# A change to a kernel

A Trainium2 kernel in raw Bass. Each change is traced through the code before it is run; then its result is given, and at the end why.

## The inputs

The reference program's inputs, by name, type and shape:

~~~text
x: float32 [128, 32, 256]
cond_2048: float32 [128, 256]
L0_cond_W_ih: float32 [256, 768]
L0_cond_W_hh: float32 [256, 768]
L0_cond_b_ih: float32 [768]
L0_cond_b_hh: float32 [768]
L1_cond_ada_w: float32 [256, 1536]
L1_cond_ada_b: float32 [1536]
L1_cond_qkv_w: float32 [256, 6144]
L1_cond_qkv_b: float32 [6144]
L1_cond_out_w: float32 [2048, 256]
L1_cond_out_b: float32 [256]
L1_cond_ffn_w1: float32 [256, 1024]
L1_cond_ffn_b1: float32 [1024]
L1_cond_ffn_w2: float32 [1024, 256]
L1_cond_ffn_b2: float32 [256]
L2_cond_W_emb: float32 [256, 512]
L2_cond_b_emb: float32 [512]
L2_cond_g_norm: float32 [256]
L2_cond_W_qkv: float32 [256, 768]
L2_cond_g_q: float32 [16]
L2_cond_g_k: float32 [16]
L2_cond_W_out: float32 [256, 256]
L3_cond_coupling: float32 [256, 256]
L3_cond_bias: float32 [256]
~~~

## The kernel

This version passes the check below. Parts that the changes do not touch are left out, as marked.

~~~python
from contextlib import ExitStack
import concourse.bass as bass
from concourse import mybir
ALU = mybir.AluOpType
ACT = mybir.ActivationFunctionType
F32 = mybir.dt.float32
F32R = mybir.dt.float32r
AX_X = mybir.AxisListType.X
B, T, D = 128, 32, 256
P = 128
C = D // P
LOT_B = 16
LOTS = B // LOT_B
LOT = LOT_B * T
G = LOT // P
GB = P // T
H = 16
DH1 = 128
DH2 = D // H
# ... lines 20 to 22 left out
MLP = 4 * D
HC = P // DH2
# ... lines 25 to 38 left out
    def __init__(self, sem, per=0):
        self.sem, self.per = sem, per
    def at(self, turn, k):
        return turn * self.per + k
class Chain:
    def __init__(self, eng, sem):
        self.eng, self.sem, self.base, self.k = eng, sem, 0, 0
    def start(self, base):
        self.base, self.k = base, 0
    def link(self, ins):
        ins.then_inc(self.sem, 1)
        self.k += 1
        self.eng.wait_ge(self.sem, self.base + self.k)
# ... lines 52 to 88 left out
class Ring:
    def __init__(self, fills, banks, filled, emptied, lead=0, only=None):
        self.fills, self.banks, self.filled_sem, self.emptied_sem = fills, banks, filled, emptied
        self.only = only
# ... lines 93 to 97 left out
        self.ahead = {w: sum(f[2] == w for f in first) for w in ("act", "dve")}
# ... lines 99 to 107 left out
    def emptied(self, turn, name, i):
        return (0 if self.only is not None else turn * self.per[self.who[(name, i)]]) + (self.nth[(name, i)] + self.ahead[self.who[(name, i)]])
# ... lines 110 to 114 left out
    def wait_free(self, eng, turn, name, i):
# ... lines 116 to 119 left out
        elif self.only is None:
            mine = self.bank(name, i)
            before = [f[:2] for f in self.fills if self.bank(*f[:2]) is mine]
            self.wait_emptied(eng, turn - 1, *before[-1])
        return self.bank(name, i)
CHAIN1, CHAIN2 = 20, 23
def build(nc, A, out):
    with ExitStack() as ctx:
        def sb(name, shape, dt=F32):
            return ctx.enter_context(nc.sbuf_tensor(name, shape, dt))
        def sem(name, per=0):
            return Signal(ctx.enter_context(nc.semaphore(name)), per)
        bank = [ctx.enter_context(nc.psum_tensor(f"bank{i}", [P, 512], F32)) for i in range(8)]
        y_bank = bank[4:6]
        x_feat = sb("x_feat", [P, C, T, B])
        w_ring = sb("w_ring", [P, 2, UNIT, 2, PIECE], F32R)
        xm_high, xm_low = sb("xm_high", [P, C, LOT], F32R), sb("xm_low", [P, C, LOT], F32R)
        w_out = sb("w_out", [P, H, D])
        w_f1 = sb("w_f1", [P, C, MLP])
        w_f2 = sb("w_f2", [P, MLP // P, D])
        w_qkv2 = sb("w_qkv2", [P, C, 3 * D])
        w_out2 = sb("w_out2", [P, C, D])
        mod = sb("mod", [P, 16, B])
        col = sb("col", [P, N_ROWS])
        bsum = sb("bsum", [P, 4])
        ident = sb("ident", [P, P])
        k_mask = sb("k_mask", [P, HC])
        minus_half = sb("minus_half", [P, 2 * H])
# ... lines 148 to 154 stand in the diff
        condT = kept[:, C * D:].rearrange("p (c b) -> p c b", c=C)
        x_rows = view("x_rows", 0, T * D).rearrange("p (t d) -> p t d", t=T)
        ada_w = view("ada_w", 16384, 3072).rearrange("p (c n) -> p c n", c=C)
        w_emb = view("w_emb", 19456, 1024).rearrange("p (c n) -> p c n", c=C)
        coup_rows = view("coup_rows", 20480, 512).rearrange("p (c n) -> p c n", c=C)
        w_ih = view("w_ih", 11520, 1536).rearrange("p (c n) -> p c n", c=C)
# ... lines 161 to 167 stand in the diff
        one_z = view("one_z", 1024, 256).rearrange("p (c b) -> p c b", c=C)
        z_h = view("z_h", 1280, 256).rearrange("p (c b) -> p c b", c=C)
        pre_n = view("pre_n", 1536, 256).rearrange("p (c b) -> p c b", c=C)
        cand = view("cand", 1792, 256).rearrange("p (c b) -> p c b", c=C)
        plain = [view("plain0", 2048, PIECES // 2 * PIECE), view("plain1", 14592, PIECES // 2 * PIECE)]
# ... lines 173 to 192 left out
        q2T = view("q2T", 15872, 512).rearrange("p (s c n) -> p s c n", s=2, c=C)
        prob2 = view("prob2", 16384, 512)
        qk_sq = prob2
        k_wide = view("k_wide", 16896, 2048).rearrange("p (c b h t) -> p c b h t", c=C, b=GB, h=HC)
        V_WIDE = 18944
# ... lines 198 to 207 stand in the diff
        stats = sb("stats", [P, G, 6])
        mean_var = sb("mean_var", [P, G, 2])
        spread = sb("spread", [P, G])
        rstd = sb("rstd", [P, G])
        stats3, mean_var3, spread3, rstd3 = (sb(n, s) for n, s in (("stats3", [P, G, 6]), ("mean_var3", [P, G, 2]), ("spread3", [P, G]), ("rstd3", [P, G])))
# ... lines 213 to 243 left out
        exp_ready, probT_ready = sem("exp_ready", QUADS), sem("probT_ready", QUADS)
        exp2_ready, probT2_ready = sem("exp2_ready", G), sem("probT2_ready", G)
        oT_used, y_ready, yT_ready = sem("oT_used", QUADS - 1), sem("y_ready", 2), sem("yT_ready", 4)
        doubled = sem("doubled", 1)
# ... lines 248 to 254 stand in the diff
        q_rise_ready, q_rise3_ready, q_twice3_ready, q_part3_ready = (
            sem(n, 1) for n in ("q_rise_ready", "q_rise3_ready", "q_twice3_ready", "q_part3_ready"))
        p_rise_ready, p_rise3_ready, p_twice3_ready, p_part3_ready, p_raw_ready = (
            sem(n, 1) for n in ("p_rise_ready", "p_rise3_ready", "p_twice3_ready", "p_part3_ready", "p_raw_ready"))
        q_raw_ready, minus_ready = sem("q_raw_ready", C), sem("minus_ready")
        outT_ready, turned, out_ready, out_sent, rows_free = sem("outT_ready", 1), sem("turned", 1), sem("out_ready", 1), sem("out_sent", 16), sem("rows_free", 1)
# ... lines 261 to 267 left out
        kept_rows = nc.dram_tensor("kept_rows", (P, C * (D + B)), F32).ap()
# ... lines 269 to 280 left out
        def _(sp):
# ... lines 282 to 287 left out
            for name, arg in (("g_q", "L2_cond_g_q"), ("g_k", "L2_cond_g_k")):
                src = A[arg].rearrange("(a o d) -> a o d", a=1, o=1).to_broadcast([1, HC, DH2])
                sp.dma_start(row(name).rearrange("a (h d) -> a h d", d=DH2), src).then_inc(rows_in.sem, 16)
# ... lines 291 to 313 left out
            for par in range(2):
                sp.sem_inc(split_sent[par].sem, 16)
            def unit(q):
                sp.dma_start(w_ring[:, q % 2, :, :, :].bitcast(F32), w_parts[:, q * UNIT:(q + 1) * UNIT, :, :]).then_inc(unit_in[q % 2].sem, 16)
            for half in range(2):
                with sp.Fori(0, PIECES // 4) as i:
                    for par in range(2):
                        t = 2 * i + (half * (PIECES // 2) + par)
                        sp.wait_ge(low_split.sem, low_split.at(t, 1))
                        sp.dma_start(w_parts[:, bass.ds(t, 1), :, :].rearrange("p t a n -> p (t a) n"), split_out[:, par, :, :].bitcast(F32))\
                          .then_inc(split_sent[par].sem, 16)
                for par in range(2):
                    sp.wait_ge(split_sent[par].sem, split_sent[par].at((half + 1) * (PIECES // 4), 16))
# ... lines 327 to 342 left out
            with sp.Fori(0, T) as t:
                sp.wait_ge(out_ready.sem, out_ready.at(t, 1))
                sp.dma_start(out[:, bass.ds(t, 1), :].rearrange("b t d -> b (t d)"), out_rows).then_inc(out_sent.sem, 16)
# ... lines 346 to 349 left out
        def _(pool):
            pool.memset(ident[:, :], 0.0).then_inc(ident_step.sem, 1)
            pool.memset(k_mask[:, :], 1.0).then_inc(ident_step.sem, 1)
            pool.memset(minus_half[:, :], -0.5).then_inc(ident_step.sem, 1)
            pool.wait_ge(ident_step.sem, 3)
            pool.affine_select(out=k_mask[:, :], in_=k_mask[:, :], compare_op=ALU.is_ge, fill=0.0,
                               base=0, pattern=[[-DH2, HC]], channel_multiplier=1).then_inc(ident_step.sem, 1)
            pool.wait_ge(ident_step.sem, 4)
            pool.affine_select(out=k_mask[:, :], in_=k_mask[:, :], compare_op=ALU.is_ge, fill=0.0,
                               base=DH2 - 1, pattern=[[DH2, HC]], channel_multiplier=-1).then_inc(consts.sem, 1)
            pool.affine_select(out=ident[:, :], in_=ident[:, :], compare_op=ALU.not_equal, fill=1.0,
                               base=0, pattern=[[-1, P]], channel_multiplier=1).then_inc(consts.sem, 1)
            pool.sem_inc(x_added.sem, 2)
            def add_state(t, par):
                pool.wait_ge(h_ready.sem, h_ready.at(t, 4))
                xt = x_feat[:, :, bass.ds(t, 1), :].rearrange("p c t b -> p c (t b)")
                pool.tensor_tensor(xt, xt, h_buf[:, 1 - par], ALU.add).then_inc(x_added.sem, 1)
            def take_wait(k):
                pool.tensor_tensor(pool_tick[:, k:k + 1], minus_half[:, 0:1], minus_half[:, 0:1], ALU.add)
            def split(t, turn, par, half, k):
                w = plain[half][:, bass.ds(k * PIECE, PIECE)]
                pool.wait_ge(split_sent[par].sem, split_sent[par].at(turn, 16))
                take_wait(0)
                pool.tensor_tensor(split_out[:, par, 0, :], w, no_low, ALU.subtract).then_inc(high_split.sem, 1)
                pool.wait_ge(high_split.sem, high_split.at(t, 1))
                take_wait(1)
                pool.tensor_tensor(split_out[:, par, 1, :], w, split_out[:, par, 0, :].bitcast(F32), ALU.subtract).then_inc(low_split.sem, 1)
            with pool.Fori(0, (T - PIECES) // 2) as i:
                for par in range(2):
                    add_state(i * 2 + par, par)
# ... lines 380 to 382 left out
            for half in range(2):
                with pool.Fori(0, PIECES // 4) as i:
                    for par in range(2):
                        add_state(i * 2 + (half * (PIECES // 2) + T - PIECES + par), par)
                        split(i * 2 + (half * (PIECES // 2) + par), i + half * (PIECES // 4), par, half, i * 2 + par)
            pool.wait_ge(x_added.sem, T + 2)
            def power(src, dst, dst_ready):
                n = src.shape[1]
                pool.tensor_tensor(dst, src, minus_half[:, 0:n], ALU.pow).then_inc(dst_ready.sem, 1)
# ... lines 392 to 394 left out
            def lot(s, r, ahead):
# ... lines 396 to 407 left out
                if ahead is not None:
                    lead_in(ahead)
            lead_in(0)
            for par in range(2):
                pool.wait_ge(split_sent[par].sem, split_sent[par].at(PIECES // 2, 16))
# ... lines 413 to 420 left out
            def sum_out(t):
                pool.wait_ge(q_ready.sem, q_ready.at(t, 4 * C + C))
                xt = x_feat[:, :, bass.ds(t, 1), :].rearrange("p c t b -> p c (t b)")
                pool.tensor_tensor(net["outT"], xt, q_of[0], ALU.add).then_inc(outT_ready.sem, 1)
            def rest(t, i):
                pool.wait_ge(p_fall_ready.sem, p_fall_ready.at(t, i + 1))
                pool.tensor_tensor(net["p_rest"], net["p_fall"], p_of[0] if i < 3 else net["p_part3"], ALU.add).then_inc(p_rest_ready.sem, 1)
            def net_step(t, before):
                rest(t, 0)
                if before is not None:
                    sum_out(before)
                rest(t, 1)
                pool.tensor_tensor(net["p_rise"], p_of[1], p_of[0], ALU.subtract).then_inc(p_rise_ready.sem, 1)
                pool.wait_ge(q_ready.sem, q_ready.at(t, C + C))
                pool.tensor_tensor(net["q_rise"], q_of[1], q_of[0], ALU.subtract).then_inc(q_rise_ready.sem, 1)
                rest(t, 2)
                pool.wait_ge(p_rise3_ready.sem, p_rise3_ready.at(t, 1))
                pool.wait_ge(p_twice3_ready.sem, p_twice3_ready.at(t, 1))
                pool.tensor_tensor(net["p_part3"], net["p_rise3"], net["p_twice3"], ALU.add).then_inc(p_part3_ready.sem, 1)
                pool.wait_ge(p_part3_ready.sem, p_part3_ready.at(t, 1))
                rest(t, 3)
                pool.wait_ge(q_rise3_ready.sem, q_rise3_ready.at(t, 1))
                pool.wait_ge(q_twice3_ready.sem, q_twice3_ready.at(t, 1))
                pool.tensor_tensor(net["q_part3"], net["q_rise3"], net["q_twice3"], ALU.add).then_inc(q_part3_ready.sem, 1)
            net_step(0, None)
            with pool.Fori(0, T // 2 - 1) as i:
                net_step(2 * i + 1, 2 * i)
                net_step(2 * i + 2, 2 * i + 1)
            net_step(T - 1, T - 2)
            sum_out(T - 1)
        def set_fill(pe, name):
            at = order.index(name)
            if at >= 8:
                before = order[at - 8]
                pe.wait_ge({"act": set_act, "dve": set_dve}[set_who[before]].sem, set_emptied[before])
            return set_bank[name]
        @block.tensor
        def _(pe):
            mm = pe.matmul
# ... lines 460 to 463 left out
            for c in range(C):
                pe.transpose(ps[:, c * P:(c + 1) * P], cond[:, c * P:(c + 1) * P], ident[:, :])
            pe.transpose(ps[:, 256:256 + N_ROWS], rows[0:N_ROWS, :], ident[0:N_ROWS, 0:N_ROWS]).then_inc(set_filled.sem, 1)
            pe.wait_ge(coup_in.sem, 16)
            ps = set_fill(pe, "coup")
            for c in range(C):
                for j in range(C):
                    last = pe.transpose(ps[:, c * D + j * P:c * D + (j + 1) * P], coup_rows[:, j, c * P:(c + 1) * P], ident[:, :])
            last.then_inc(set_filled.sem, 1)
            for i in range(X_PAIRS):
# ... lines 474 to 476 left out
                for tt in range(2):
                    for c in range(C):
                        last = pe.transpose(ps[:, (c * 2 + tt) * P:(c * 2 + tt + 1) * P], x_rows[:, 2 * i + tt, c * P:(c + 1) * P], ident[:, :])
# ... lines 480 to 482 left out
            for j in range(16):
                if j % 4 == 0:
                    ps = set_fill(pe, f"mod{j // 4}")
                for c in range(C):
                    w = ada_w[:, c, j * P:(j + 1) * P] if j < 12 else w_emb[:, c, (j - 12) * P:(j - 11) * P]
                    last = mm(ps[:, (j % 4) * B:(j % 4 + 1) * B], w, condT[:, c, :], start=(c == 0), stop=(c == C - 1))
# ... lines 489 to 501 left out
            def gru_hidden(par, t):
                pe.wait_ge(h_ready.sem, h_ready.at(t, 2))
                for k, j0 in ((0, 0), (3, 4), (1, 2)):
                    for c in range(C):
                        for j in range(2):
                            last = mm(bank[4 * par + k][:, j * B:(j + 1) * B], w_hh[:, c, (j0 + j) * P:(j0 + j + 1) * P], h_buf[:, par, c, :],
                                      start=(k == 3 and j == 0 and c == 0), stop=(j == 1 and c == 1), skip_group_check=True)
# ... lines 509 to 524 left out
            def to_tokens(ring, s, name, src, ready, turn, before):
                for c in range(C):
                    pe.wait_ge(ready.sem, ready.at(turn, before + c + 1))
                    for j in range(2):
                        ps = begin(ring, s, name, j) if c == 0 else ring.bank(name, j)
                        for gg in range(2):
                            last = pe.transpose(ps[:, gg * D + c * P:gg * D + (c + 1) * P], src[:, c, (2 * j + gg) * P:(2 * j + gg + 1) * P], ident[:, :])
                        if c == C - 1:
                            last.then_inc(ring.filled_sem, 1)
            def to_features(ring, s, name, src, ready=None, turn=None, before=0):
                for g in range(G):
                    if ready is not None:
                        pe.wait_ge(ready.sem, ready.at(turn, before + g + 1))
                    for c in range(C):
                        ps = begin(ring, s, name, c) if g == 0 else ring.bank(name, c)
                        last = pe.transpose(ps[:, g * P:(g + 1) * P], src[:, g, c * P:(c + 1) * P], ident[:, :])
                        if g == G - 1:
                            last.then_inc(ring.filled_sem, 1)
            def project_split(ps, wide, narrow):
                last_pass = (C - 1, 1, 0)
                for c in range(C):
                    for n, w in ((0, 0), (0, 1), (1, 0)):
                        last = mm(ps[:, :], narrow(c, n), wide(c, w), start=((c, n, w) == (0, 0, 0)), stop=((c, n, w) == last_pass))
# ... lines 548 to 550 left out
            def project(s, name, i, w):
                ps = begin(ring1, s, name, i)
                for c in range(C):
                    last = mm(ps[:, :], w[:, c, :], xm[:, c, :], start=(c == 0), stop=(c == C - 1))
# ... lines 555 to 565 left out
            def scores(s, q):
                ring1.wait_emptied(pe, s, "k", QUAD * q + QUAD - 1)
                ps = begin(ring1, s, "s", q)
                for g in range(G):
                    for h in range(QUAD):
                        for b in range(GB):
                            tok = slice(g * P + b * T, g * P + (b + 1) * T)
                            at_col = (g * QUAD + h) * T
                            last = mm(ps[b * T:(b + 1) * T, at_col:at_col + T], qT[:, h, tok], kT[:, h, tok], start=True, stop=True)
                last.then_inc(ring1.filled_sem, 1)
            def attend(s, q):
                pe.wait_ge(probT_ready.sem, probT_ready.at(s, q + 1))
                ring1.wait_emptied(pe, s, "v", G * q + G - 1)
                for h in range(QUAD):
                    ps = begin(ring1, s, "o", QUAD * q + h)
                    for g in range(G):
                        last = mm(ps[:, g * P:(g + 1) * P], v_tok[:, g, h * DH1:(h + 1) * DH1], probT[:, g * QUAD + h, :], start=True, stop=True)
                    last.then_inc(ring1.filled_sem, 1)
            def project_out(s, q):
                for h in range(QUAD):
                    ring1.wait_emptied(pe, s, "o", QUAD * q + h)
                    for c in range(C):
                        last = mm(y_bank[c][:, :], w_out[:, QUAD * q + h, c * P:(c + 1) * P], oT[:, h, :],
                                  start=(q == 0 and h == 0), stop=(q == QUADS - 1 and h == QUAD - 1))
                last.then_inc((oT_used if q < QUADS - 1 else y_ready).sem, 1)
            def mlp(s, ahead):
                pe.wait_ge(mod_ready.sem, mod_ready.at(s, C + 1))
                first = []
                for m in range(2):
                    first.append(begin(ring1, s, "h", m))
                    mm(first[m][:, :], w_f1[:, 0, m * P:(m + 1) * P], xm[:, 0, :], start=True, stop=False)
                pe.wait_ge(mod_ready.sem, mod_ready.at(s, 2 * C))
                for m in range(MLP // P):
                    if m < 2:
                        mm(first[m][:, :], w_f1[:, 1, m * P:(m + 1) * P], xm[:, 1, :], start=False, stop=True).then_inc(ring1.filled_sem, 1)
                    else:
                        project(s, "h", m, w_f1[:, :, m * P:(m + 1) * P])
                if ahead is not None:
                    lead_tokens(ahead)
                for m in range(MLP // P):
                    ring1.wait_emptied(pe, s, "h", m)
                    for c in range(C):
                        last = mm(y_bank[c][:, :], w_f2[:, m, c * P:(c + 1) * P], hT[:, m, :], start=(m == 0), stop=(m == MLP // P - 1))
                    if m == 3 and ahead is not None:
                        lead_features(ahead)
# ... lines 611 to 615 left out
            def project2(r):
                for g in range(G):
                    ps = begin(ring_of(r), r, "qk", g)
                    for c in range(C):
                        last = mm(ps[:, :], xm3[:, c, g * P:(g + 1) * P], w_qkv2[:, c, 0:2 * D], start=(c == 0), stop=(c == C - 1))
                    last.then_inc(ring_of(r).filled_sem, 1)
            def turn2(r, g):
                pe.wait_ge(qkn_ready.sem, qkn_ready.at(r, g + 1))
                ps = begin(ring_of(r), r, "t", g)
                for k in range(4):
                    last = pe.transpose(ps[:, k * P:(k + 1) * P], qk2[:, g, k * P:(k + 1) * P], ident[:, :])
                last.then_inc(ring_of(r).filled_sem, 1)
            def values2(r, g):
                ps = begin(ring_of(r), r, "v", g)
                for c in range(C):
                    last = mm(ps[:, 0:D], xm3[:, c, g * P:(g + 1) * P], w_qkv2[:, c, 2 * D:3 * D], start=(c == 0), stop=(c == C - 1))
                last.then_inc(ring_of(r).filled_sem, 1)
            def scores2(r, g):
                ring_of(r).wait_emptied(pe, r, "t", g)
                ps = begin(ring_of(r), r, "s", g)
                for c in range(C):
                    for b in range(GB):
                        last = mm(ps[b * T:(b + 1) * T, c * D:(c + 1) * D], q2T[:, g % 2, c, b * T:(b + 1) * T],
                                  k_wide[:, c, b, :, :].rearrange("p h t -> p (h t)"), start=True, stop=True)
                last.then_inc(ring_of(r).filled_sem, 1)
            def attend2(r, g, chunks=range(C)):
                for c in chunks:
# ... lines 643 to 648 left out
                    for k in range(2):
                        for pair in range(HC // 2):
                            h = c * HC + 2 * pair + k
                            last = mm(ps[pair * T:(pair + 1) * T, c * P:(c + 1) * P], v_wide[:, h, :], probT[:, h, :],
                                      start=(k == 0), stop=(k == 1), skip_group_check=True)
                last.then_inc(ring_of(r).filled_sem, 1) if C - 1 in chunks else None
            def project_out2(r, g):
                ring_of(r).wait_emptied(pe, r, "o", g)
                ps = begin(ring_of(r), r, "w", g)
                for c in range(C):
                    last = mm(ps[:, 0:D], o2T[:, c, :], w_out2[:, c, :], start=(c == 0), stop=(c == C - 1))
# ... lines 660 to 663 left out
            def lot(s, r, ahead):
# ... lines 665 to 733 left out
                if s is not None:
                    mlp(s, ahead)
# ... lines 736 to 741 left out
            lot(None, LOTS - 1, None)
            ring3.wait_emptied(pe, LOTS - 1, "xo", 1)
            def turn_out(t):
                pe.wait_ge(outT_ready.sem, outT_ready.at(t, 1))
# ... lines 746 to 760 stand in the diff
                    for k in range(C):
                        pe.wait_ge(tanh_ready.sem, tanh_ready.at(t, C * i + k + 1))
                        for j in range(C):
                            last = mm(pair[j][:, 0:B], coupT[:, k, j * P:(j + 1) * P], net["tanh"][:, k, :], start=False, stop=(k == C - 1), skip_group_check=True)
                            if k == C - 1:
                                last.then_inc(coupled.sem, 1)
                    if i == 1 and before is not None:
# ... lines 768 to 778 stand in the diff
            def filled_set(name):
                act.wait_ge(set_filled.sem, set_ord[name])
                return set_bank[name]
            for i in range(1, X_PAIRS, 2):
                ps = filled_set(f"x{i}")
                act.activation(x_feat[:, :, 2 * i:2 * i + 2, :], ps[:, :].rearrange("p (c t b) -> p c t b", c=C, t=2), ACT.Copy).then_inc(set_act.sem, 1)
            act.wait_ge(set_dve.sem, SET_DVE)
            with act.Fori(0, T // 2) as i:
                for par in range(2):
                    t = i * 2 + par
                    act.wait_ge(gates_ready.sem, gates_ready.at(t, 1))
                    for c in range(C):
                        act.activation(gate_r[:, c, :], bank[4 * par][:, c * B:(c + 1) * B], ACT.Sigmoid, bias=bsum[:, c:c + 1]).then_inc(r_ready.sem, 1)
                    act.wait_ge(gates_ready.sem, gates_ready.at(t, 3))
                    for c in range(C):
                        act.activation(gate_z[:, c, :], bank[4 * par + 1][:, c * B:(c + 1) * B], ACT.Sigmoid, bias=bsum[:, 2 + c:3 + c]).then_inc(z_ready.sem, 1)
                    for c in range(C):
                        act.wait_ge(pre_ready.sem, pre_ready.at(t, c + 1))
                        act.activation(cand[:, c, :], pre_n[:, c, :], ACT.Tanh).then_inc(n_ready.sem, 1)
                        if c == 0:
                            act.wait_ge(z_ready.sem, z_ready.at(t, 2))
                            act.activation(one_z, gate_z, ACT.Copy, scale=-1.0, bias=1.0).then_inc(one_z_ready.sem, 1)
# ... lines 801 to 805 left out
            def stage(s):
                if not isinstance(s, int) or s > 0:
                    act.wait_ge(ring1.filled_sem, ring1.filled(s - 1, "m2", 1))
                    act.activation(tick[:, 3:4], minus_half[:, 0:1], ACT.Copy)
                for c in range(C):
                    act.activation(x_lot[:, c, :].rearrange("p (b t) -> p b t", t=T),
                                   x_feat[:, c, :, bass.ds(s * LOT_B, LOT_B)].rearrange("p t b -> p b t"), ACT.Copy).then_inc(staged.sem, 1)
            def lead(s):
                if not isinstance(s, int) or s > 0:
                    act.wait_ge(doubled.sem, doubled.at(s - 1, 1))
                for j in range(2):
                    empty(ring1, s - 1, "xin", j, x0_tok[:, 2 * j:2 * j + 2, :].rearrange("p g d -> p (g d)"), 512, ACT.Copy)
                for c in range(C):
                    act.wait_ge(xm_ready.sem, xm_ready.at(s, c + 1))
                    act.activation(xm_high[:, c, :], xm_sum[:, c, :], ACT.Copy).then_inc(xm_high_ready.sem, 1)
            def q_and_k(s, q):
                if q > 0:
                    ring1.wait_filled(act, s, "s", q - 1)
                for h in range(QUAD * q, QUAD * q + QUAD):
                    for name, dst, k in (("q", qT, h), ("k", kT, H + h)):
                        empty(ring1, s, name, h, dst[:, h % QUAD, :], 512, ACT.Identity, bias=column("qkv_b", k))
            def values(s, q):
                for g in range(G):
                    empty(ring1, s, "v", G * q + g, v_tok[:, g, :], 512, ACT.Copy)
# ... lines 830 to 832 left out
            def outputs(s, q):
                if q > 0:
                    act.wait_ge(oT_used.sem, oT_used.at(s, q))
                for h in range(QUAD * q, QUAD * q + QUAD):
                    empty(ring1, s, "o", h, oT[:, h % QUAD, :], 512, ACT.Identity, bias=column("qkv_b", 2 * H + h))
            def project2(r):
                for g in range(G):
                    empty(ring_of(r), r, "qk", g, qk2[:, g, :], 512, ACT.Copy)
# ... lines 841 to 844 left out
            def values2(r, g):
                ps = ring_of(r).wait_filled(act, r, "v", g)
                for k in range(2):
                    own = arena[:, V_WIDE + k * (T + DH2):V_WIDE + k * (T + DH2) + H // 2 * 2 * T].rearrange("p (h n) -> p h n", n=2 * T)[:, :, 0:DH2]
                    ins = act.activation(own, ps[:, 0:D].rearrange("p (h k d) -> p h k d", k=2, d=DH2)[:, :, k, :], ACT.Copy)
                ins.then_inc(ring_of(r).emptied_sem["act"], 1)
            def outputs2(r, g):
                empty(ring_of(r), r, "o", g, o2T[:, :, :].rearrange("p c n -> p (c n)"), D, ACT.Copy)
            def leave2(r):
                for c in range(C):
                    ps = ring_of(r).wait_filled(act, r, "xo", c)
                    act.activation(tick[:, 1 + c:2 + c], minus_half[:, 0:1], ACT.Copy)
                    act.activation(x_feat[:, c, :, bass.ds(r * LOT_B, LOT_B)], ps[:, :].rearrange("p (b t) -> p t b", t=T), ACT.Copy)\
                       .then_inc(ring_of(r).emptied_sem["act"], 1)
            def lot(s, r, ahead):
# ... lines 860 to 895 left out
                if ahead is not None:
                    stage(ahead)
# ... lines 898 to 900 left out
                if ahead is not None:
                    lead(ahead)
# ... lines 903 to 907 left out
                lot(s, s - 1, s + 1)
            lot(LOTS - 1, LOTS - 2, None)
            lot(None, LOTS - 1, None)
            ring3.wait_emptied(act, LOTS - 1, "xo", 1)
            def send_out(t):
# ... lines 913 to 927 stand in the diff
                        act.activation(net["tanh"][:, c, :], q_of[i][:, c, :], ACT.Tanh).then_inc(tanh_ready.sem, 1)
                        act.activation(net["sq"][:, c, :], q_of[i][:, c, :], ACT.Square).then_inc(q_sq_ready.sem, 1)
# ... lines 930 to 939 stand in the diff
                        act.activation(net["p_rise3"], net["p_rise"], ACT.Copy, scale=1 / 3).then_inc(p_rise3_ready.sem, 1)
                    if i == 2:
# ... lines 942 to 957 stand in the diff
            chain = Chain(dve, set_chain.sem)
            link = chain.link
            def filled_set(name):
                dve.wait_ge(set_filled.sem, set_ord[name])
                return set_bank[name]
            ps = filled_set("turn")
            dve.wait_ge(consts.sem, 2)
            link(dve.tensor_copy(condT[:, :, :].rearrange("p c b -> p (c b)"), ps[:, 0:C * B]))
# ... lines 966 to 969 left out
            link(dve.tensor_scalar(k_mask[:, :], k_mask[:, :], column("g_k"), None, ALU.mult))
            ps = filled_set("coup")
            dve.tensor_copy(coupT[:, :, :].rearrange("p c n -> p (c n)"), ps[:, :]).then_inc(set_dve.sem, 1)
            for i in range(0, X_PAIRS, 2):
                ps = filled_set(f"x{i}")
                dve.tensor_copy(x_feat[:, :, 2 * i:2 * i + 2, :], ps[:, :].rearrange("p (c t b) -> p c t b", c=C, t=2)).then_inc(set_dve.sem, 1)
            for j in range(16):
                if j % 4 == 0:
                    ps = filled_set(f"mod{j // 4}")
                src = ps[:, (j % 4) * B:(j % 4 + 1) * B]
                bias = column("ada_b", j) if j < 12 else column("b_emb", j - 12)
                if j // 2 * 2 in (SCALE1, SCALE2, SCALE3):
                    ins = dve.tensor_scalar(mod[:, j, :], src, bias, 1.0, ALU.add, ALU.add)
                else:
                    ins = dve.tensor_scalar(mod[:, j, :], src, bias, None, ALU.add)
                if j % 4 == 3:
                    ins.then_inc(set_dve.sem, 1)
                else:
                    link(ins)
            for c in range(C):
                link(dve.tensor_scalar(mod[:, SCALE3 + c, :], mod[:, SCALE3 + c, :], column("g_norm", c), None, ALU.mult))
# ... lines 991 to 994 left out
            for c in range(C):
                ins = dve.tensor_tensor(w_out2[:, c, c * P:(c + 1) * P], w_out2[:, c, c * P:(c + 1) * P], ident[:, :], ALU.add)
                if c == C - 1:
                    ins.then_inc(set_dve.sem, 1)
                else:
                    link(ins)
            with dve.Fori(0, T // 2) as i:
                for par in range(2):
                    t = i * 2 + par
                    dve.wait_ge(gates_ready.sem, gates_ready.at(t, 2))
                    for c in range(C):
                        dve.wait_ge(r_ready.sem, r_ready.at(t, c + 1))
                        dve.scalar_tensor_tensor(pre_n[:, c, :], bank[4 * par + 3][:, c * B:(c + 1) * B], column("b_hh", 4 + c), gate_r[:, c, :],
                                                 ALU.add, ALU.mult).then_inc(r_used.sem, 1)
                    for c in range(C):
                        dve.wait_ge(r_used.sem, r_used.at(t, c + 1))
                        dve.scalar_tensor_tensor(pre_n[:, c, :], bank[4 * par + 2][:, c * B:(c + 1) * B], column("b_ih", 4 + c), pre_n[:, c, :],
                                                 ALU.add, ALU.add).then_inc(pre_ready.sem, 1)
                    dve.wait_ge(z_ready.sem, z_ready.at(t, 2))
                    dve.tensor_tensor(z_h, gate_z, h_buf[:, par], ALU.mult).then_inc(z_h_ready.sem, 1)
                    dve.wait_ge(one_z_ready.sem, one_z_ready.at(t, 1))
                    for c in range(C):
                        dve.wait_ge(n_ready.sem, n_ready.at(t, c + 1))
                        dve.tensor_tensor(cand[:, c, :], cand[:, c, :], one_z[:, c, :], ALU.mult).then_inc(prod_ready.sem, 1)
                    dve.wait_ge(x_added.sem, x_added.at(t, 1))
                    for c in range(C):
                        dve.wait_ge(prod_ready.sem, prod_ready.at(t, c + 1))
                        dve.tensor_tensor(h_buf[:, 1 - par, c, :], cand[:, c, :], z_h[:, c, :], ALU.add).then_inc(h_ready.sem, 1)
            one, two = Chain(dve, chain1.sem), Chain(dve, chain2.sem)
            LEAD_LINKS = 2
            def of_lot(k, c, s):
                return mod[:, k + c, bass.ds(s * LOT_B, LOT_B)].rearrange("p (b o) -> p b o", o=1).to_broadcast([P, LOT_B, T])
            def tokens(ap):
                return ap.rearrange("p (b t) -> p b t", t=T)
            def moments(src, stats, mean_var, chain):
                for g in range(G):
                    ins = dve.bn_stats(stats[:, g, :], src[:, g, :])
                chain.link(ins)
                dve.memset(tick[:, 0:1], 0.0)
                for g in range(G):
                    ins = dve.bn_aggr(mean_var[:, g, :], stats[:, g, :])
                chain.link(ins)
            def normalise(s, k, src, meanwhile=lambda: None):
                moments(src, stats, mean_var, one)
# ... lines 1039 to 1041 left out
                for g in range(G):
                    dve.tensor_scalar(xn[:, g, :], src[:, g, :], mean_var[:, g, 0:1], rstd[:, g:g + 1], ALU.subtract, ALU.mult)\
                       .then_inc(xn_ready.sem, 1)
            def normalise3(r):
                moments(x2_tok, stats3, mean_var3, two)
                two.link(dve.tensor_tensor(spread3[:, :], mean_var3[:, :, 0], mean_var3[:, :, 0], ALU.mult))
                dve.scalar_tensor_tensor(spread3[:, :], spread3[:, :], EPS, mean_var3[:, :, 1], ALU.add, ALU.add).then_inc(spread3_ready.sem, 1)
                dve.wait_ge(rstd3_ready.sem, rstd3_ready.at(r, 1))
                for g in range(G):
                    dve.tensor_scalar(xn3[:, g, :], x2_tok[:, g, :], rstd3[:, g:g + 1], None, ALU.mult).then_inc(xn3_ready.sem, 1)
            def modulate(ring, turn, name, dst, lot_of, scale, shift, ready):
                for c in range(C):
                    ps = ring.wait_filled(dve, turn, name, c)
                    dve.tensor_tensor(tokens(dst[:, c, :]), tokens(ps[:, :]), of_lot(scale, c, lot_of), ALU.mult).then_inc(ring.emptied_sem["dve"], 1)
# ... lines 1056 to 1059 left out
            def per_head(ap):
                return ap.rearrange("p (h o) -> p h o", o=1).to_broadcast([P, 16, T])
# ... lines 1062 to 1065 left out
            def shares(turn, k, layer, prob, exp_ready, probT_ready, chain, before_turn):
# ... lines 1067 to 1069 left out
                chain.link(dve.tensor_tensor(heads(prob), heads(prob), per_head(soft_inv[:, layer, :]), ALU.mult))
                before_turn()
                for b in range(GB):
                    rows_b = slice(b * T, (b + 1) * T)
                    ins = dve.transpose(probT[rows_b, :, b * T:(b + 1) * T], heads(prob)[rows_b, :, :])
                ins.then_inc(probT_ready.sem, 1)
            def gate(s, which, bias, k):
                dve.wait_ge(y_ready.sem, y_ready.at(s, which + 1))
                for c in range(C):
                    dve.scalar_tensor_tensor(tokens(yT[:, c, :]), tokens(y_bank[c][:, :]), column(bias, c), of_lot(k, c, s),
                                             ALU.add, ALU.mult).then_inc(yT_ready.sem, 1)
            def add_tokens(ring, turn, name, dst, other):
                for j in range(2):
                    ps = ring.wait_filled(dve, turn, name, j)
                    pair = slice(2 * j, 2 * j + 2)
                    dve.tensor_tensor(dst[:, pair, :].rearrange("p g d -> p (g d)"), ps[:, :],
                                      other[:, pair, :].rearrange("p g d -> p (g d)"), ALU.add).then_inc(ring.emptied_sem["dve"], 1)
# ... lines 1087 to 1094 left out
            def sum_squares(r):
                for g in range(G):
                    dve.wait_ge(sq_ready.sem, sq_ready.at(r, g + 1))
                    two.link(dve.tensor_reduce(ss2[:, g, :], qk_sq.rearrange("p (h d) -> p h d", d=DH2), AX_X, ALU.add))
                    dve.tensor_scalar(ss2[:, g, :], ss2[:, g, :], 1.0 / DH2, EPS, ALU.mult, ALU.add).then_inc(ss2_ready.sem, 1)
            def norm_heads(r, g):
                dve.wait_ge(rstd2_ready.sem, rstd2_ready.at(r, g + 1))
                qk = qk2[:, g, :].rearrange("p (h d) -> p h d", d=DH2)
                dve.tensor_tensor(qk, qk, rstd2[:, g, :].rearrange("p (h o) -> p h o", o=1).to_broadcast([P, 2 * H, DH2]), ALU.mult)\
                   .then_inc(qkn_ready.sem, 1)
            def widen(r, g):
                if g > 0:
# ... lines 1107 to 1117 stand in the diff
                dve.tensor_tensor(x2_tok[:, g, :], ps[:, 0:D], x2_tok[:, g, :], ALU.add).then_inc(ring_of(r).emptied_sem["dve"], 1)
            def lot(s, r, ahead):
                if s is not None:
                    one.start(LEAD_LINKS + s * CHAIN1)
                if r is not None:
# ... lines 1123 to 1175 left out
                if ahead is not None:
                    lead(ahead)
                if s is not None:
                    gate(s, 1, "ffn_b2", GATE2)
                assert s is None or ahead is None or one.k == CHAIN1, one.k
                assert r is None or two.k == CHAIN2, two.k
# ... lines 1182 to 1194 left out
            def cubed(t, i, c):
                dve.wait_ge(q_sq_ready.sem, q_sq_ready.at(t, C * i + c + 1))
                dve.scalar_tensor_tensor(net["v"][:, c, :], net["sq"][:, c, :], -3.0 - (1 / STEP[3] if i == 3 else 0.0), q_of[i][:, c, :],
                                         ALU.add, ALU.mult).then_inc(v_ready.sem, 1)
            def based(t, i, c):
                dve.wait_ge(v_ready.sem, v_ready.at(t, C * i + c + 1))
                if i == 3 and c == 0:
                    dve.wait_ge(q_part3_ready.sem, q_part3_ready.at(t, 1))
                dve.scalar_tensor_tensor(net["base"][:, c, :], net["v"][:, c, :], -STEP[i] / 3, (q_of[0] if i < 3 else net["q_part3"])[:, c, :],
                                         ALU.mult, ALU.add).then_inc(base_ready.sem, 1)
            def raised(t, i, c):
                dve.wait_ge(base_ready.sem, base_ready.at(t, C * i + c + 1))
                dve.wait_ge(coupled.sem, coupled.at(t, C * i + c + 1))
                dst = q_of[i + 1] if i < 3 else net["q_raw"]
                dve.scalar_tensor_tensor(dst[:, c, :], bank[2 * (i % 2) + c][:, 0:B], STEP[i], net["base"][:, c, :], ALU.mult, ALU.add)\
                   .then_inc(q_ready.sem if i < 3 else q_raw_ready.sem, 1)
            def clip_q(t, c):
                dve.wait_ge(q_raw_ready.sem, q_raw_ready.at(t, c + 1))
                dve.tensor_scalar(q_of[0][:, c, :], net["q_raw"][:, c, :], CLAMP, -CLAMP, ALU.min, ALU.max).then_inc(q_ready.sem, 1)
            def next_p(t, i):
                dve.wait_ge(q_ready.sem, q_ready.at(t, C * i + C))
                dve.wait_ge(p_rest_ready.sem, p_rest_ready.at(t, i + 1))
                dve.scalar_tensor_tensor(p_of[i + 1] if i < 3 else net["p_raw"], q_of[i], STEP[i] * EPSILON, net["p_rest"], ALU.mult, ALU.add)\
                   .then_inc(p_ready.sem if i < 3 else p_raw_ready.sem, 1)
            def clip_p(t):
                dve.wait_ge(p_raw_ready.sem, p_raw_ready.at(t, 1))
# ... lines 1221 to 1234 stand in the diff
                    if i == 3:
                        clip_q(t, 1)
            net_step(0)
            with dve.Fori(0, T // 2 - 1) as i:
                net_step(2 * i + 1)
                net_step(2 * i + 2)
            net_step(T - 1)
# ... lines 1242 to 1245 left out
def kernel(**inputs):
# ... lines 1247 to 1256 left out
    out = nc.dram_tensor("out_x", (B, T, D), F32, kind="ExternalOutput").ap()
# ... lines 1258 to 1260 left out
~~~

## The check

Each version is built for the chip and then run in the instruction-level simulator with its race detector on. The run must end, and the outputs must be finite and agree with the reference within bounds. A version can fail by a data race, a semaphore race, a deadlock, NaN or inf, wrong values, a read of memory that it has not written, or a refusal by the build. The simulator fills memory that was never written with NaN and refuses most reads of bytes that still belong to an earlier tile.

## Change 1, to the kernel above

~~~diff
--- before.py
+++ after.py
@@ -148,7 +148,7 @@
         ARENA = 21120
         arena = sb("arena", [P, ARENA])
         def view(name, at, size):
-            assert at + size <= ARENA
+            assert at + size <= ARENA, name
             return arena[:, at:at + size]
         kept = view("kept", 10752, C * (D + B))
         coupT = kept[:, 0:C * D].rearrange("p (c n) -> p c n", c=C)
@@ -161,7 +161,6 @@
         w_hh = view("w_hh", 13056, 1536).rearrange("p (c n) -> p c n", c=C)
         cond = view("cond", 15872, 256)
         rows = view("rows", 16128, 128)
-        gq_row = view("gq_row", 16256, 128)
         h_buf = view("h_buf", 0, 512).rearrange("p (s c b) -> p s c b", s=2, c=C)
         gate_r = view("gate_r", 512, 256).rearrange("p (c b) -> p c b", c=C)
         gate_z = view("gate_z", 768, 256).rearrange("p (c b) -> p c b", c=C)
@@ -198,10 +197,11 @@
         v_wide = view("v_wide", V_WIDE, H * T).rearrange("p (h n) -> p h n", h=H)
         q_of = [view(f"q{i}", 256 * i, 256).rearrange("p (c b) -> p c b", c=C) for i in range(4)]
         p_of = [view(f"p{i}", 1024 + 256 * i, 256).rearrange("p (c b) -> p c b", c=C) for i in range(4)]
-        names = ("drive", "tanh", "sq", "v", "base", "q_rise", "q_rise3", "q_twice3", "q_part3", "q_raw",
+        names = ("drive0", "drive1", "tanh", "sq", "v", "base", "q_rise", "q_rise3", "q_twice3", "q_part3", "q_raw",
                  "p_fall", "p_rest", "p_rise", "p_rise3", "p_twice3", "p_part3", "p_raw", "outT")
         net = {n: view(n, 2048 + 256 * k, 256).rearrange("p (c b) -> p c b", c=C) for k, n in enumerate(names)}
-        minus_ident = view("minus_ident", 7168, P)
+        drive_of = (net["drive0"], net["drive1"])
+        minus_ident = view("minus_ident", 7424, P)
         out_rows = view("out_rows", 8192, 256)
         o2T = sb("o2T", [P, C, P])
         tick, pool_tick = sb("tick", [P, 4]), sb("pool_tick", [P, 2])
@@ -248,7 +248,7 @@
         sq_ready, ss2_ready, rstd2_ready, qkn_ready = sem("sq_ready", G), sem("ss2_ready", G), sem("rstd2_ready", G), sem("qkn_ready", G)
         chain1, chain2 = sem("chain1", CHAIN1), sem("chain2", CHAIN2)
         zeroed = sem("zeroed")
-        drive_ready, drive_used = sem("drive_ready", C), sem("drive_used", 1)
+        drive_ready = sem("drive_ready", C)
         tanh_ready, q_sq_ready, coupled, q_ready = (sem(n, 4 * C) for n in ("tanh_ready", "q_sq_ready", "coupled", "q_ready"))
         v_ready, base_ready = sem("v_ready", 4 * C), sem("base_ready", 4 * C)
         p_ready, p_fall_ready, p_rest_ready = sem("p_ready", 4), sem("p_fall_ready", 4), sem("p_rest_ready", 4)
@@ -746,15 +746,13 @@
                 for c in range(C):
                     last = pe.transpose(bank[4][:, c * P:(c + 1) * P], net["outT"][:, c, :], ident[:, :])
                 last.then_inc(turned.sem, 1)
-            def net_step(t, before):
+            def net_step(t, par, before):
                 for i in range(4):
                     pair = bank[2 * (i % 2):2 * (i % 2) + 2]
                     if i == 0:
                         pe.wait_ge(drive_ready.sem, drive_ready.at(t, C))
                     for j in range(C):
-                        last = mm(pair[j][:, 0:B], ident[:, :], net["drive"][:, j, :], start=True, stop=False, skip_group_check=True)
-                    if i == 3:
-                        last.then_inc(drive_used.sem, 1)
+                        mm(pair[j][:, 0:B], ident[:, :], drive_of[par][:, j, :], start=True, stop=False, skip_group_check=True)
                     pe.wait_ge(p_ready.sem, p_ready.at(t, i + 1))
                     for j in range(C):
                         mm(pair[j][:, 0:B], minus_ident, p_of[i][:, j, :], start=False, stop=False, skip_group_check=True)
@@ -768,11 +766,12 @@
                         turn_out(before)
             pe.wait_ge(minus_ready.sem, 1)
             pe.wait_ge(kept_in.sem, 16)
-            net_step(0, None)
+            net_step(0, 0, None)
             with pe.Fori(0, T // 2 - 1) as i:
-                net_step(2 * i + 1, 2 * i)
-                net_step(2 * i + 2, 2 * i + 1)
-            net_step(T - 1, T - 2)
+                net_step(2 * i + 1, 1, 2 * i)
+                net_step(2 * i + 2, 0, 2 * i + 1)
+            net_step(T - 1, 1, T - 2)
+            pe.wait_ge(out_ready.sem, T - 1)
             turn_out(T - 1)
         @block.scalar
         def _(act):
@@ -913,15 +912,15 @@
                 act.wait_ge(turned.sem, turned.at(t, 1))
                 act.wait_ge(rows_free.sem, rows_free.at(t, 1))
                 act.activation(out_rows, bank[4][:, 0:D], ACT.Copy).then_inc(out_ready.sem, 1)
-            def drive(t):
-                for c in range(C):
-                    act.activation(net["drive"][:, c, :], x_feat[:, c, bass.ds(t, 1), :].rearrange("p t b -> p (t b)"), ACT.Identity,
+            def drive(t, par):
+                for c in range(C):
+                    act.activation(drive_of[par][:, c, :], x_feat[:, c, bass.ds(t, 1), :].rearrange("p t b -> p (t b)"), ACT.Identity,
                                    bias=column("bias", c)).then_inc(drive_ready.sem, 1)
             def fall(t, i):
                 act.wait_ge(p_ready.sem, p_ready.at(t, i + 1))
                 act.activation(net["p_fall"], p_of[i], ACT.Copy, scale=(1 / 3 if i == 3 else 0.0) - STEP[i] * EPSILON * BETA,
                                bias=STEP[i] * EPSILON * ALPHA).then_inc(p_fall_ready.sem, 1)
-            def net_step(t, before, ahead):
+            def net_step(t, par, before, ahead):
                 for i in range(4):
                     for c in range(C):
                         act.wait_ge(q_ready.sem, q_ready.at(t, C * i + c + 1))
@@ -930,10 +929,9 @@
                     if i < 3:
                         fall(t, i + 1)
                     elif ahead is not None:
-                        act.wait_ge(drive_used.sem, drive_used.at(t, 1))
-                        act.activation(tick[:, 1:2], minus_half[:, 0:1], ACT.Copy)
-                        drive(ahead)
                         fall(ahead, 0)
+                    if i == 0 and ahead is not None:
+                        drive(ahead, 1 - par)
                     if i == 1:
                         act.activation(net["p_twice3"], p_of[2], ACT.Copy, scale=2 / 3).then_inc(p_twice3_ready.sem, 1)
                         act.wait_ge(p_rise_ready.sem, p_rise_ready.at(t, 1))
@@ -942,16 +940,16 @@
                         act.activation(net["q_twice3"], q_of[2], ACT.Copy, scale=2 / 3).then_inc(q_twice3_ready.sem, 1)
                         act.wait_ge(q_rise_ready.sem, q_rise_ready.at(t, 1))
                         act.activation(net["q_rise3"], net["q_rise"], ACT.Copy, scale=1 / 3).then_inc(q_rise3_ready.sem, 1)
-                        if before is not None:
-                            send_out(before)
+                    if i == 3 and before is not None:
+                        send_out(before)
             act.activation(minus_ident, ident[:, :], ACT.Copy, scale=-1.0).then_inc(minus_ready.sem, 1)
-            drive(0)
+            drive(0, 0)
             fall(0, 0)
-            net_step(0, None, 1)
+            net_step(0, 0, None, 1)
             with act.Fori(0, T // 2 - 1) as i:
-                net_step(2 * i + 1, 2 * i, 2 * i + 2)
-                net_step(2 * i + 2, 2 * i + 1, 2 * i + 3)
-            net_step(T - 1, T - 2, None)
+                net_step(2 * i + 1, 1, 2 * i, 2 * i + 2)
+                net_step(2 * i + 2, 0, 2 * i + 1, 2 * i + 3)
+            net_step(T - 1, 1, T - 2, None)
             send_out(T - 1)
         @block.vector
         def _(dve):
@@ -1107,11 +1105,11 @@
                     ring_of(r).wait_filled(dve, r, "s", g - 1)
                 ps = ring_of(r).wait_filled(dve, r, "t", g)
                 dve.tensor_scalar(q2T[:, g % 2, :, :].rearrange("p c n -> p (c n)"), ps[:, 0:D], column("g_q"), None, ALU.mult)
-                for c in range(C):
-                    for b in range(GB):
-                        src = ps[:, D + c * P + b * T:D + c * P + (b + 1) * T].rearrange("p (o t) -> p o t", o=1).to_broadcast([P, HC, T])
-                        mask = k_mask[:, :].rearrange("p (h o) -> p h o", o=1).to_broadcast([P, HC, T])
-                        ins = dve.tensor_tensor(k_wide[:, c, b, :, :], src, mask, ALU.mult)
+                mask = k_mask[:, :].rearrange("p (a h o) -> p a h o", a=1, o=1).to_broadcast([P, GB // 2, HC, T])
+                for c in range(C):
+                    for b in range(0, GB, 2):
+                        src = ps[:, D + c * P + b * T:D + c * P + (b + 2) * T].rearrange("p (b o t) -> p b o t", b=2, o=1).to_broadcast([P, 2, HC, T])
+                        ins = dve.tensor_tensor(k_wide[:, c, b:b + 2, :, :], src, mask, ALU.mult)
                 ins.then_inc(ring_of(r).emptied_sem["dve"], 1)
             def add_out2(r, g):
                 ps = ring_of(r).wait_filled(dve, r, "w", g)
@@ -1221,14 +1219,14 @@
                 dve.tensor_scalar(p_of[0], net["p_raw"], CLAMP, -CLAMP, ALU.min, ALU.max).then_inc(p_ready.sem, 1)
             def net_step(t):
                 for i in range(4):
+                    next_p(t, i)
                     cubed(t, i, 0)
-                    next_p(t, i)
-                    based(t, i, 0)
-                    cubed(t, i, 1)
                     if i == 3:
                         clip_p(t)
+                    cubed(t, i, 1)
+                    based(t, i, 0)
+                    based(t, i, 1)
                     raised(t, i, 0)
-                    based(t, i, 1)
                     if i == 3:
                         clip_q(t, 0)
                     raised(t, i, 1)
~~~

### Trace

1. The hunks, in order.
 - `view`: the assert gains a message. `gq_row` (16256..16384) is dropped.
 - `names` grows from 18 to 19 (`drive0`, `drive1`), `minus_ident` moves from 7168 to 7424, and `drive_of` is new.
 - `drive_used` is gone.
 - PE `net_step` takes `par`, reads `drive_of[par]` and makes no `drive_used` increment. A wait on `out_ready` comes before the last `turn_out`.
 - ACT `drive(ahead, 1 - par)` moves to i == 0, and `send_out(before)` moves from i == 2 to i == 3.
 - DVE `widen` handles two b per `tensor_tensor`.
 - DVE `net_step`: `next_p` comes first, and the cubed and based pairs are regrouped.

2. Space. Name k sits at 2048 + 256k, so the last of 19, `outT`, covers 6656..6912. `minus_ident` covers 7424..7552, `out_rows` 8192..8448 and `kept` starts at 10752. The views are disjoint. Views of the lots may share these bytes, but ACT passes `ring3.wait_emptied(act, LOTS - 1, "xo", 1)` before `minus_ident` and `drive(0, 0)`. Other uses of `gq_row`, if any, lie in left-out lines; the printed `rows` loads go through `row(name)`.

3. Who writes each drive buffer before PE reads it? `drive(0, 0)` fills `drive0` and raises `drive_ready` to 2. PE step 0 has par 0 and waits for 0*2+2 = 2. In ACT step 0, i == 0, `drive(1, 1)` raises it to 4, which PE step 1 (par 1) awaits. Loop trip 0: step 1 par 1 drives 2 into buffer 0, and step 2 par 0 drives 3 into buffer 1. Trip 14: step 29 drives 30 into 0, step 30 drives 31 into 1, and step 31 reads 1. All increments come from one engine in count order, so running ahead cannot satisfy a wait with the wrong fill.

4. Is the removed `drive_used` needed? `drive(t+1, 1-par)` overwrites what PE read in step t-1 up to i == 3. ACT has by then waited on `q_ready.at(t, 1)` and `at(t, 2)`, whose last increments come from `clip_q(t-1, c)`. That waits on `q_raw_ready`, from `raised(t-1, 3, c)`, which waits on `coupled.at(t-1, 7)` and `at(t-1, 8)`. PE attaches `coupled` to matmuls issued after the drive matmuls, and the Trainium skill's TensorE page has matmuls start and complete in program order. So every drive read of step t-1 is over. The removed `tick` activation stood only between the removed wait and `drive`; now the p_fall activation precedes.

5. Bank 4 after `send_out` moved. PE's `turn_out(t)` runs in step t+1 at i == 1, and must follow ACT's read in `send_out(t-1)`, now at the end of step t. PE's step t+1 matmuls wait for `tanh_ready.at(t+1, ...)`, and those activations come after `send_out(t-1)` on the same ACT queue; the PSUM page calls ScalarE's queue strict FIFO. FIFO issue alone could leave a question about completion of the read. However, the `tanh_ready` increments are attached to activations behind that read and fire at their completion, and PE waits for them at i == 0 and i == 1 before `turn_out(t)`. Formerly the read preceded i == 3's tanh, so the guard just shifts by one round.
 The last trip: `send_out(30)` comes after i == 3's tanh of step 31, so tanh no longer covers `turn_out(31)`. The new `pe.wait_ge(out_ready.sem, T - 1)` asks for 31, which is sends 0..30. That closes it, and `send_out(31)` is the 32nd increment, so PE does not wait on itself.

6. Can `send_out` block ACT? At step t, i == 3 it waits on `turned.at(t-1, 1)`, raised by PE at i == 1 of step t, before PE needs anything later from ACT. `rows_free` is incremented in left-out lines for buffer `out_rows`; its count per send is unchanged.

7. Can `next_p` first deadlock DVE? `next_p(t, 0)` needs `p_rest_ready.at(t, 1)`, from pool `rest(t, 0)`, from `fall(t, 0)`, from `clip_p(t-1)`, already issued. `next_p(t, 1)` needs `rest(t, 1)`, from `fall(t, 1)` in ACT i == 0, which needs `next_p(t, 0)` and q values already produced. `next_p(t, 2)` needs `rest(t, 2)`, which pool reaches after q_rise; that waits for `q_ready.at(t, 4)`, done by `raised(t, 0)`. `next_p(t, 3)` needs `rest(t, 3)` after p_part3; ACT's p_rise3 and p_twice3 are at i == 1 and `fall(t, 3)` at i == 2, needing `next_p(t, 2)`. None waits for a cubed or raised of the same i. `clip_p(t)` needs only `p_raw_ready`, and `fall(t+1, 0)` follows ACT's squares, so `cubed(t, 3, 1)` is also fed.

8. Do earlier writes overrun readers? `next_p(t, 0)` overwrites `p_of[1]`: PE's step t-1 read precedes the `coupled` values DVE awaited, and ACT and pool reads precede `p_rest_ready.at(t-1, 4)`. `p_of[2]` is read by p_twice3, which p_part3 awaited. `p_of[3]` is read by PE at i == 3, before `coupled`. `clip_p(t)` overwrites `p_of[0]`: PE read it at i == 0, and pool's `rest` and p_rise finished before `p_rest_ready.at(t, 4)`.
 `v` and `base` are split by c: cubed 0, cubed 1, based 0, based 1, raised 0, raised 1, each read with its own count in that c order, so v, base and q counts still rise 2i+1, 2i+2. `sq[:, c]` is rewritten only after `raised(t, i, c)` or `clip_q`, which follows `cubed(t, i, c)`. `based(t, 3, 0)` still waits for `q_part3_ready`, and `based(t, 3, 1)` follows it.

9. `widen`: GB = 4, HC = 8, T = 32. For b = 0 and 2 the source is 64 PSUM columns as [P, 2, 1, 32], broadcast to [P, 2, 8, 32]. The mask is [P, 1, 8, 1] broadcast to [P, GB // 2 = 2, 8, 32], and the output is `k_wide[:, c, b:b+2]`, also [P, 2, 8, 32]. The highest column is 256 + 128 + 128 = 512, the bank's end. Is three free dims legal? The DVE page names the layout `s3s3d3_tt` with three 3-D patterns, and the SBUF page takes partitions from dim 0 apart. So three free dims fit. One input is PSUM, one SBUF. Values match element by element, and the final instruction still releases the ring.

10. No fault was found. The riskiest access is ACT's early write of `drive_of[1-par]` without `drive_used`; `act.wait_ge(q_ready.sem, q_ready.at(t, C * i + c + 1))` at i == 0 closes it through `clip_q` and `coupled`. Next is bank 4 at the tail, closed by the wait on `out_ready`. Residual doubt lies in left-out lines and the wider access pattern. The forecast is a pass.

Verdict before the run: it passes the check (chance of passing: 88 in 100).

### Result

The version passed the check.

## Why change 1 passed

A near version failed with a data race:

~~~text
PsumBankConflict: PSUM bank conflict (core 0): PE WRITE(bank4) and the earlier Activation READ(bank4) both use PSUM bank 4, partitions 0-31, and nothing orders them: the earlier instruction is Activation instruction #1983 and engine PE is only synchronized with Activation instructions through #1982.
Prior Instruction I-5966 : ACT Activation wait:S[rows_free]>=31 out=[dt.float32@arena_set+8192:[[21120, 128], [1, 256]]] in=[dt.float32@bank4_set:[[512, 128], [1, 256]], 0, 1, 0] func=ActivationFunctionType.Copy  update:S[out_ready]++1
[cut]
~~~

From that version to this one (the hunks that bear on the fault; 4 others are left out):

~~~diff
--- before.py
+++ after.py
@@ -773,4 +772,5 @@
                 net_step(2 * i + 2, 0, 2 * i + 1)
             net_step(T - 1, 1, T - 2)
+            pe.wait_ge(out_ready.sem, T - 1)
             turn_out(T - 1)
         @block.scalar
~~~

The easiest place to break is bank 4 at the tail. `send_out(before)` now runs at `i == 3`, after that step's tanh activations, so ACT's read of bank 4 in `send_out(30)` follows the last tanh PE waits for in step 31. PE then calls `turn_out(31)`, which writes bank 4. Its own wait on `outT_ready` says nothing of that read.

The near version lacked `pe.wait_ge(out_ready.sem, T - 1)`. Its message shows an Activation read waiting on `rows_free>=31`. Since `rows_free.at(t, 1)` is t + 1, this is `send_out(30)`. PE was synchronized only through #1982; the read is #1983, the next ACT instruction. The PE write's id is cut, but in the network steps only `turn_out` writes bank 4, and the only one after the read in `send_out(30)` is `turn_out(T - 1)`. The new wait asks for 31 increments, sends 0 to 30, so the read is complete. `send_out(31)` gives the 32nd and is not needed.

Inside the loop no such wait is required: step t+1's tanh activations come after `send_out(t-1)` on ACT, and PE waits for them before `turn_out(t)`. In the kernel before the change, `send_out` at `i == 2` preceded the `i == 3` tanh, which protected the tail.

The deciding rule, two engines on one bank must be ordered, is in the message and the Trainium skill's PSUM page. The simulator pass settles nothing about the chip.

The trace in hindsight. The forecast was right. Step 5 decided it: it saw that `send_out(30)` comes after the last tanh of step 31, and that waiting for 31 covers sends 0 to 30. The near version's message confirms that exact gap. Recounted: 19 names end at 6912, the loop has 15 trips, and `drive_of` alternates as step 3 says.

Step 2 (`row(name)` and other uses of `gq_row`) and step 6 (`rows_free` increments) leaned on left-out lines. The starting counts of `q_ready` and `p_ready`, used in steps 4 and 7, are not printed either. The pass settles these for the simulator; a chip was not run.

To carry over. When a PSUM read moves past the activation whose semaphore covered it, check the peeled last iteration for a wait that covers the read before the bank is written again.
